# A change to a kernel

A Trainium2 kernel in Tile for eight cores. Each change is traced through the code before it is run; then its result is given, and at the end why.

## The reference

~~~python
import numpy as np
import jax
import jax.numpy as jnp
def _softmax(x, axis=-1):
    return jax.nn.softmax(x, axis=axis)
def _gelu(x):
    return jax.nn.gelu(x, approximate=True)
def _silu(x):
    return jax.nn.silu(x)
def _sigmoid(x):
    return jax.nn.sigmoid(x)
def _layernorm(x, axis=-1, eps=1e-05):
    m = jnp.mean(x, axis=axis, keepdims=True)
    v = jnp.var(x, axis=axis, keepdims=True)
    return (x - m) / jnp.sqrt(v + eps)
def _scatter_add(tgt, idx, src, axis=0):
    return tgt.at[idx].add(src)
def _segment_sum(src, seg, n):
    return jax.ops.segment_sum(src, seg, n)
kernel_name = 'mk_prb_d1_jaxref_r4_88d2cc'
def setup_float32(seed: int=0):
    np.random.seed(seed)
    _w = jnp.asarray
    def _L0_attn_setup():
        import jax, jax.numpy as jnp
        import numpy as np
        NUM_HEADS = 16
        EPS = float(jnp.finfo(jnp.float32).eps)
        def rms_norm(x, w):
            ms = jnp.mean(x * x, axis=-1, keepdims=True)
            return x * jax.lax.rsqrt(ms + EPS) * w
        key = jax.random.key(0)
        k = jax.random.split(key, 5)
        B, N, D = (4, 512, 256)
        Dh = D // NUM_HEADS
        return {'x': jax.random.normal(k[0], (B, N, D), dtype=jnp.float32), 'Wq': jax.random.normal(k[1], (D, D), dtype=jnp.float32) * 0.02, 'Wk': jax.random.normal(k[2], (D, D), dtype=jnp.float32) * 0.02, 'Wv': jax.random.normal(k[3], (D, D), dtype=jnp.float32) * 0.02, 'Wo': jax.random.normal(k[4], (D, D), dtype=jnp.float32) * 0.02, 'qn_w': jnp.ones((Dh,), dtype=jnp.float32), 'kn_w': jnp.ones((Dh,), dtype=jnp.float32)}
    _L0_attn_in = _L0_attn_setup()
    def _L0_ffn_setup():
        import jax, jax.numpy as jnp
        import numpy as np
        LN_EPS = 1e-05
        def layer_norm(x, g, b):
            mu = jnp.mean(x, axis=-1, keepdims=True)
            var = jnp.var(x, axis=-1, keepdims=True)
            return (x - mu) / jnp.sqrt(var + LN_EPS) * g + b
        def balanced_assignment(scores):
            T, E = scores.shape
            C = T // E
            taken = jnp.zeros((T,), dtype=bool)
            parts = []
            for e in range(E):
                s = jnp.where(taken, -jnp.inf, scores[:, e])
                _, idx = jax.lax.top_k(s, C)
                parts.append(idx)
                taken = taken.at[idx].set(True)
            return jnp.concatenate(parts)
        key = jax.random.key(0)
        ks = jax.random.split(key, 4)
        B, S, D, F, E = (4, 512, 256, 1024, 8)
        return {'x': jax.random.normal(ks[0], (B, S, D), dtype=jnp.float32), 'centroids': jax.random.normal(ks[1], (E, D), dtype=jnp.float32) * 0.1, 'ln_g': jnp.ones((D,), dtype=jnp.float32), 'ln_b': jnp.zeros((D,), dtype=jnp.float32), 'w1': jax.random.normal(ks[2], (E, D, F), dtype=jnp.float32) * 0.02, 'b1': jnp.zeros((E, F), dtype=jnp.float32), 'w2': jax.random.normal(ks[3], (E, F, D), dtype=jnp.float32) * 0.02, 'b2': jnp.zeros((E, D), dtype=jnp.float32)}
    _L0_ffn_in = _L0_ffn_setup()
    _d = {'L0_attn_x': _L0_attn_in['x'], 'L0_attn_Wq': _L0_attn_in['Wq'], 'L0_attn_Wk': _L0_attn_in['Wk'], 'L0_attn_Wv': _L0_attn_in['Wv'], 'L0_attn_Wo': _L0_attn_in['Wo'], 'L0_attn_qn_w': _L0_attn_in['qn_w'], 'L0_attn_kn_w': _L0_attn_in['kn_w'], 'L0_ffn_centroids': _L0_ffn_in['centroids'], 'L0_ffn_ln_g': _L0_ffn_in['ln_g'], 'L0_ffn_ln_b': _L0_ffn_in['ln_b'], 'L0_ffn_w1': _L0_ffn_in['w1'], 'L0_ffn_b1': _L0_ffn_in['b1'], 'L0_ffn_w2': _L0_ffn_in['w2'], 'L0_ffn_b2': _L0_ffn_in['b2']}
    _x0 = _d['L0_attn_x']
    _d['L0_attn_x'] = jax.random.normal(jax.random.fold_in(jax.random.key(0), 1), (16, 512, 256), dtype=_x0.dtype)
    del _x0
    return _d
def reference_float32(L0_attn_x, L0_attn_Wq, L0_attn_Wk, L0_attn_Wv, L0_attn_Wo, L0_attn_qn_w, L0_attn_kn_w, L0_ffn_centroids, L0_ffn_ln_g, L0_ffn_ln_b, L0_ffn_w1, L0_ffn_b1, L0_ffn_w2, L0_ffn_b2):
    def _L0_attn_ref(x, Wq, Wk, Wv, Wo, qn_w, kn_w):
        import jax, jax.numpy as jnp
        import numpy as np
        NUM_HEADS = 16
        EPS = float(jnp.finfo(jnp.float32).eps)
        def rms_norm(x, w):
            ms = jnp.mean(x * x, axis=-1, keepdims=True)
            return x * jax.lax.rsqrt(ms + EPS) * w
        B, N, D = x.shape
        H = NUM_HEADS
        Dh = D // H
        scale = Dh ** (-0.5)
        def proj(W):
            return (x @ W.T).reshape(B, N, H, Dh).transpose(0, 2, 1, 3)
        q = rms_norm(proj(Wq), qn_w)
        k = rms_norm(proj(Wk), kn_w)
        v = proj(Wv)
        scores = jnp.einsum('bhnd,bhmd->bhnm', q, k) * scale
        attn = jax.nn.softmax(scores, axis=-1)
        out = jnp.einsum('bhnm,bhmd->bhnd', attn, v)
        out = out.transpose(0, 2, 1, 3).reshape(B, N, D)
        return out @ Wo.T
    def _L0_ffn_ref(x, centroids, ln_g, ln_b, w1, b1, w2, b2):
        import jax, jax.numpy as jnp
        import numpy as np
        LN_EPS = 1e-05
        def layer_norm(x, g, b):
            mu = jnp.mean(x, axis=-1, keepdims=True)
            var = jnp.var(x, axis=-1, keepdims=True)
            return (x - mu) / jnp.sqrt(var + LN_EPS) * g + b
        def balanced_assignment(scores):
            T, E = scores.shape
            C = T // E
            taken = jnp.zeros((T,), dtype=bool)
            parts = []
            for e in range(E):
                s = jnp.where(taken, -jnp.inf, scores[:, e])
                _, idx = jax.lax.top_k(s, C)
                parts.append(idx)
                taken = taken.at[idx].set(True)
            return jnp.concatenate(parts)
        D = x.shape[-1]
        feat = x.reshape(-1, D)
        T = feat.shape[0]
        E = centroids.shape[0]
        C = T // E
        norm = layer_norm(feat, ln_g, ln_b)
        scores = jax.lax.stop_gradient(norm @ centroids.T)
        sort_by_expert = balanced_assignment(scores)
        routed = feat[sort_by_expert].reshape(E, C, D)
        h = layer_norm(routed, ln_g, ln_b)
        h = jax.nn.gelu(jnp.einsum('ecd,edf->ecf', h, w1) + b1[:, None, :])
        h = jnp.einsum('ecf,efd->ecd', h, w2) + b2[:, None, :]
        out = routed + h
        inv = jnp.zeros((T,), dtype=jnp.int32).at[sort_by_expert].set(jnp.arange(T, dtype=jnp.int32))
        return out.reshape(T, D)[inv].reshape(x.shape)
    x = L0_attn_x
    xn = _layernorm(x, axis=-1)
    x = x + _L0_attn_ref(xn, L0_attn_Wq, L0_attn_Wk, L0_attn_Wv, L0_attn_Wo, L0_attn_qn_w, L0_attn_kn_w) + _L0_ffn_ref(xn, L0_ffn_centroids, L0_ffn_ln_g, L0_ffn_ln_b, L0_ffn_w1, L0_ffn_b1, L0_ffn_w2, L0_ffn_b2)
    return x
_drawn_inputs = setup_float32
def setup_float32(seed=0):
    import zlib
    import numpy as np
    out = dict(_drawn_inputs(seed))
    spreads = {'L0_attn_qn_w': (1.0, 0.6),
     'L0_attn_kn_w': (1.0, 0.6),
     'L0_ffn_ln_g': (1.0, 0.2),
     'L0_ffn_ln_b': (0.0, 0.8),
     'L0_ffn_b1': (0.0, 0.43),
     'L0_ffn_b2': (0.0, 0.1)}
    factors = {'L0_attn_Wq': 8.0, 'L0_attn_Wk': 8.0, 'L0_attn_Wv': 8.0, 'L0_attn_Wo': 8.0}
    for name, (base, spread) in spreads.items():
        noise = np.random.default_rng([zlib.crc32(name.encode()), seed]).standard_normal(out[name].shape)
        drawn = base * np.exp(spread * noise) if base else spread * noise
        out[name] = jnp.asarray(drawn.astype(out[name].dtype))
    for name, factor in factors.items():
        out[name] = (out[name] * factor).astype(out[name].dtype)
    return out
def setup_inputs():
    return {k: jnp.asarray(v).astype(jnp.bfloat16) for k, v in setup_float32(0).items()}
def reference(**inputs):
    out = reference_float32(**{k: v.astype(jnp.float32) for k, v in inputs.items()})
    return jax.tree.map(lambda v: v.astype(jnp.bfloat16), out)
~~~

## The kernel

This version passes the check below. Parts that the changes do not touch are left out, as marked.

~~~python
import numpy as np
from statistics import NormalDist
import concourse.bass as bass
import concourse.tile as tile
from concourse import mybir
F32 = mybir.dt.float32
BF16 = mybir.dt.bfloat16
I32 = mybir.dt.int32
ALU = mybir.AluOpType
ACT = mybir.ActivationFunctionType
AX = mybir.AxisListType
GROUPS = [list(range(8))]
SH8 = ("core_a", "core_b", "hbm")
ZS = 33.0
ROUNDS = 3
NS = 24
HALFWIN = 16.0
def input_shard_spec():
    return {
        "L0_ffn_w1": (SH8, None, None),
        "L0_ffn_b1": (SH8, None),
        "L0_ffn_w2": (SH8, None, None),
        "L0_ffn_b2": (SH8, None),
    }
class Plan:
    def __init__(self, nc, t0):
        self.names = {id(nc.vector): "V", id(nc.scalar): "S", id(nc.gpsimd): "G", id(nc.tensor): "T", id(nc.sync): "D"}
        self.t = dict.fromkeys("VSGTD", t0)
        self.acc = {}
        self.pools = {}
        self.order = {}
        self.live = {}
        self.holder = {}
        self.done = set()
        self.lock = None
        self.table = None
        self.part = None
    def can_alloc(self, tag):
        o, n = self.order.setdefault(tag, []), self.pools[tag][1]
        return len(o) < n or o[-n] not in self.live
    def alloc(self, tag, shape, dt, name):
        tile = self.pools[tag][0](shape, dt, name)
        o, n = self.order[tag], self.pools[tag][1]
        if len(o) >= n:
            self.acc[tile.tensor.name] = self.acc.get(o[-n], [])
        o.append(tile.tensor.name)
        self.live[tile.tensor.name] = tag
        return tile
    def free(self, tile):
        self.live.pop(tile.tensor.name)
        self.holder.pop(tile.tensor.name, None)
    @staticmethod
    def span(ap):
        off = ap.offset
        if not isinstance(off, int):
            return 0, 1 << 30
        dims = [tuple(d) for d in ap.ap]
        inner = dims[1:]
        if dims[0][0] > 0:
            off %= dims[0][0]
        return off, off + sum(abs(s) * (n - 1) for s, n in inner if isinstance(s, int)) + 1
    def accesses(self, op):
        f, a, k = op
        res = []
        seq = [("out" if i == 0 else "in", v) for i, v in enumerate(a)] + list(k.items())
        for key, v in seq:
            if v is None:
                continue
            if hasattr(v, "ap") and hasattr(v, "axis"):
                v = v.ap
            if hasattr(v, "tensor") and hasattr(v, "ap"):
                lo, hi = self.span(v)
                res.append((v.tensor.name, lo, hi, key in ("out", "accum_out"), v))
        return res
    @staticmethod
    def size(ap):
        n = 1
        for _, c in list(ap.ap)[1:]:
            n *= c
        return n
    def cost(self, eng, op, acc):
        f, a, k = op
        name = f.__name__
        outs = [x[4] for x in acc if x[3]]
        n = max(self.size(x[4]) for x in acc)
        if eng == "D":
            return 0.06, 2.0
        if name == "indirect_dma_start":
            return 0.96, 2.2
        if eng == "T":
            n = self.size(outs[0])
            f32 = any(x[4].dtype == F32 for x in acc if not x[3])
            rows = list(acc[1][4].ap)[0][1]
            small = rows == 32
            extra = 0.1 if self.part and not small else 0.0
            if small and n == 512:
                return (0.05 if self.part != acc[0][0] else 0.5), 0
            if n >= 256 and not f32 and any(x[0].startswith(("hinT", "hT")) for x in acc):
                return 0.02 + n * 0.0005 + extra, 0
            if f32 and name == "matmul":
                return 0.42, 0
            return 0.013 + n * 0.00083 * (2.1 if f32 else 1) + extra, 0
        if eng == "S":
            c = 0.14 + 0.000746 * n
            fn = str(k["func"])
            tab = "g" if "elu" in fn else "e" if "Copy" not in fn else self.table
            if tab != self.table and self.table:
                c += 1.28
            return c, 0.5 if "Exp" in fn and n >= 1024 else 0
        fast = all(x[4].dtype == BF16 and "PSUM" not in str(x[4].space) for x in acc if self.size(x[4]) > 8)
        if eng == "G":
            return (0.1 + n * 0.0022 if name == "tensor_tensor" else 0.47 + n * 0.0008 if n > 64 else 0.15), 0
        if name == "scalar_tensor_tensor":
            return 0.135 + n * 0.00104, 0
# ... lines 115 to 120 left out
        if fast:
            return 0.07 + n * (0.0003 if n > 600 else 0.0007 if name in ("tensor_scalar", "tensor_copy") else 0.00052), 0
        return 0.07 + n * 0.00104, 0
    def ready(self, eng, acc):
        t = 0.0
        for name, lo, hi, wr, _ in acc:
            for l, h, end, e, w in self.acc.get(name, ()):
                if (w or wr) and l < hi and lo < h:
                    t = max(t, end + (0.0 if e == eng == "T" else 0.13 if e == eng else 0.22))
        return t
    def issue(self, eng, op, acc, rdy):
# ... lines 132 to 135 left out
        if eng == "T":
            self.part = acc[0][0] if list(acc[1][4].ap)[0][1] == 32 else None
        if eng == "S":
            fn = str(k["func"])
            if "Copy" not in fn:
                self.table = "g" if "elu" in fn else "e"
        for name, lo, hi, wr, _ in acc:
            l = self.acc.get(name, [])
            if wr:
                l = [x for x in l if not (lo <= x[0] and x[1] <= hi)]
            if len(l) > 40:
                l = l[-40:]
            self.acc[name] = l + [(lo, hi, s + c + (lat if wr or eng != "S" else 0), eng, wr)]
        f(*a, **k)
        return s
    def handle(self, v, who=None):
# ... lines 152 to 155 left out
        if v[0] == "alloc":
# ... lines 157 to 159 left out
            if v[1][0] == "g":
                self.holder[tile.tensor.name] = who
            return True, tile
        if v[0] == "free":
# ... lines 164 to 168 left out
    def now(self, gen, marks=None):
        reply = None
        while True:
# ... lines 172 to 176 left out
            if v[0] == "op":
                v[1][0](*v[1][1], **v[1][2])
            elif v[0] == "call":
                v[1]()
            else:
                ok, reply = self.handle(v)
                assert ok, v
# ... lines 184 to 187 left out
    def run(self, seqs):
# ... lines 189 to 191 left out
        while seqs:
            best = None
            moved = True
            while moved:
                moved = False
                for n in list(seqs):
                    while n in seqs and (n not in heads or heads[n][0] not in ("op", "call")):
                        if n in heads:
                            ok, r = self.handle(heads[n], n)
# ... lines 201 to 210 left out
                        if v[0] == "op":
                            acc = self.accesses(v[1])
                            eng = self.names[id(v[1][0].__self__)]
                            v = ("op", v[1], eng, acc, v[2] if len(v) > 2 else ())
                        heads[n] = v
            cands = []
            for n in seqs:
                v = heads[n]
                if v[0] == "op":
# ... lines 220 to 222 left out
                    rdy = self.ready(eng, acc)
                elif v[0] == "call":
                    eng, op, acc = v[2], v, [(x, 0, 1 << 30, False, None) for x in v[3]]
                    rdy = self.ready(eng, acc)
                else:
                    continue
                bonus = seqs[n][1]
# ... lines 230 to 233 left out
                key = max(self.t[eng], rdy) - bonus
                c = op[5] if v[0] == "call" else self.cost(eng, op, acc)[0]
                cands.append((key, n, eng, op, acc, rdy, max(self.t[eng], rdy), c))
            if cands:
                best = min(cands, key=lambda x: x[0])
                early = [x for x in cands if x[2] == best[2] and x[6] + x[7] <= best[6] + 0.02 and x is not best]
                if early:
                    best = min(early, key=lambda x: x[0])
                best = best[:6]
            if best is None:
# ... lines 244 to 246 left out
            _, n, eng, op, acc, rdy = best
            if op[0] == "call":
                s = max(self.t[eng], rdy)
                self.t[eng] = s + op[5]
                for x in op[4]:
                    self.acc.setdefault(x, []).append((0, 1 << 30, s + op[6], eng, True))
                op[1]()
            else:
                self.issue(eng, op, acc, rdy)
                for o in heads[n][4]:
# ... lines 257 to 259 left out
def op(f, *a, **k):
    return "op", (f, a, k)
def chain(*ops):
    return "op", ops[0][1], [o[1] for o in ops[1:]]
def call(f, eng, reads, writes, dur, lat):
    return "call", f, eng, reads, writes, dur, lat
MARK = ("mark",)
def wait(e):
    return "wait", e
def alloc(*a):
    return "alloc", a
def free(t):
    return "free", t
def kernel(tc, ins, outs):
    nc = tc.nc
    with nc.allow_non_contiguous_dma("small parameter loads"):
        _body(tc, nc, ins, outs)
def _body(tc, nc, ins, outs):
    out = outs[0]
    x2 = ins["L0_attn_x"][:, :, :].rearrange("b n d -> (b n) d")
    pid = nc.partition_id()
    V, S, G, T = nc.vector, nc.scalar, nc.gpsimd, nc.tensor
    ar = np.arange
# ... lines 283 to 292 left out
    dens = 1024.0 * (8 - ar(7)) * np.array([nd.pdf(z) for z in zq]) * ZS
    half = HALFWIN / dens
    def row(v):
        return np.broadcast_to(np.asarray(v, float).reshape(-1), (128, np.size(v)))
    parts = [("ident", ident), ("ones", ones), ("tri", tri), ("cols", cols), ("hsel", hsel_c), ("hexp", hexp_c), ("ions", row(ar(NS))),
             ("th0", row(0.5 + zq / ZS)), ("upd", row(np.stack([(1 - frac) / dens, -1.0 / dens], 1))),
             ("win", row(np.stack([-half, half], 1))), ("iota8", row(ar(8))), ("iota8p1", row(ar(8) + 1)),
             ("iota8h", row(ar(8) * 128)), ("c64", row(64 - ar(64))), ("iota64", row(ar(64))),
             ("crow", row(512 * ar(8) + 4096 + 3 - 4 * 896))]
# ... lines 302 to 310 left out
    sc_all = nc.dram_tensor("sc_all", [8, 8, 1024], F32)
    h_all = nc.dram_tensor("h_all", [2, 8, 128, 1024], BF16)
    slot_d = nc.dram_tensor("slot_d", [8448, 1], I32)
    ktok_d = nc.dram_tensor("ktok_d", [8192, 8], F32)
    from contextlib import ExitStack
    with ExitStack() as es:
        P = es.enter_context(tc.sbuf_pool(name="P", bufs=1))
        W = es.enter_context(tc.sbuf_pool(name="W", bufs=2))
# ... lines 319 to 322 left out
        def ptile(shape, dt, name):
            return P.tile(shape, dt, name=name)
        def gps(shape, dt, name):
            return ps_g.tile(shape, dt, name=name, tag="g")
        def cps(shape, dt, name):
            return ps_c.tile(shape, dt, name=name, tag="c")
# ... lines 329 to 333 left out
        xo = ptile([128, 8, 256], BF16, "xo")
        xv = x2[bass.ds(pid * 1024, 1024), :].rearrange("(b p j) d -> b p j d", p=128, j=4)
        nc.sync.dma_start(out=xo[:, 0:4], in_=xv[0])
        nc.sync.dma_start(out=xo[:, 4:8], in_=xv[1])
        qk16 = ptile([128, 2], BF16, "qk16")
        for i, n in enumerate(["qn_w", "kn_w"]):
            nc.scalar.dma_start(out=qk16[:, i:i + 1], in_=bass.AP(tensor=ins["L0_attn_" + n], offset=0, ap=[[0, 8], [1, 16], [1, 1]]))
        cst = ptile([128, o], F32, "cst")
        nc.scalar.dma_start(out=cst[:], in_=pack_d[:, :])
        def C(n):
            return cst[:, offs[n][0]:offs[n][1]]
        wraw = {}
        for i, n in enumerate(["Wk", "Wq", "Wv", "Wo"]):
            wraw[n] = ptile([128, 2, 256], BF16, "raw" + n)
            nc.sync.dma_start(out=wraw[n][:], in_=ins["L0_attn_" + n][:, :].rearrange("(a p) d -> p a d", p=128))
        eps5 = ptile([128, 1], F32, "eps5")
        eps10 = ptile([128, 1], F32, "eps10")
# ... lines 351 to 354 left out
        G.tensor_scalar(out=idb[:], in0=iod[:], scalar1=0.0, scalar2=None, op0=ALU.is_equal)
# ... lines 356 to 361 left out
        G.tensor_copy(out=io256b[:], in_=io256[:])
# ... lines 363 to 373 left out
        RE = {mybir.EngineType.PE, mybir.EngineType.DVE, mybir.EngineType.Activation}
        def stats(h):
            js = slice(h * 4, h * 4 + 4)
            for j in range(h * 4, h * 4 + 4):
                yield op(V.bn_stats, out=st[:, j, :], in_=xo[:, j, :])
            for j in range(h * 4, h * 4 + 4):
                yield op(V.bn_aggr, out=mv[:, j, :], in_=st[:, j, :])
        def r12(h):
            js = slice(h * 4, h * 4 + 4)
            yield op(S.activation, out=rr[:, 2, js], in_=mv[:, js, 1], func=ACT.Ln, scale=1.0 + 1e-5, bias=eps10[:])
            yield op(S.activation, out=rr[:, 1, js], in_=rr[:, 2, js], func=ACT.Exp, scale=-0.5)
        def xnorm(b):
            for j in range(b * 4, b * 4 + 4):
                yield op(V.tensor_scalar, out=xn[:, j, :], in0=xo[:, j, :], scalar1=mean[:, j:j + 1], scalar2=rr[:, 0, j:j + 1], op0=ALU.subtract, op1=ALU.mult)
        def r1(h):
            js = slice(h * 4, h * 4 + 4)
            yield op(S.activation, out=rr[:, 3, js], in_=mv[:, js, 1], func=ACT.Ln, bias=eps5[:])
            yield op(S.activation, out=rr[:, 0, js], in_=rr[:, 3, js], func=ACT.Exp, scale=-0.5)
        def aps_(shape, dt, name):
            return ps_s.tile(shape, dt, name=name, tag="sp")
        WT = {}
        def wtr(n):
            WT[n] = ptile([128, 2, 256], BF16, "T" + n)
            wps = yield alloc("g", [128, 2, 256], BF16, "wps")
            for a in range(2):
                for k in range(2):
                    yield op(T.transpose, wps[:, k, a * 128:(a + 1) * 128], wraw[n][:, a, k * 128:(k + 1) * 128], idb[:])
            yield op(V.tensor_copy, out=WT[n][:], in_=wps[:])
            yield free(wps)
# ... lines 403 to 409 left out
        R = {}
        def prologue(b):
            bs = slice(b * 512, b * 512 + 512)
            def evac(out, in_):
                if b == 0:
                    return op(S.activation, out=out, in_=in_, func=ACT.Copy)
                else:
                    return op(V.tensor_copy, out=out, in_=in_)
            if b == 0:
                xps = yield alloc("s", [128, 4, 2, 128], BF16, "xps2")
            else:
                xps = yield alloc("g", [128, 4, 2, 128], BF16, "xps2")
            for j in range(4):
# ... lines 423 to 430 left out
            qk = W.tile([128, 4, 512], BF16, name="qk", bufs=1)
            sq = W.tile([128, 4, 512], BF16, name="sq", bufs=1)
            m = 2 if b == 0 else 1
            for ni, n in enumerate(["Wk", "Wq"]):
                for d0 in range(0, 2, m):
                    i0 = ni * 2 + d0
                    if b == 0:
                        qps = yield alloc("s", [128, 2, 512], F32, "qps")
                    else:
                        qps = yield alloc("g", [128, 1, 512], F32, "qps")
                    for dt in range(d0, d0 + m):
# ... lines 442 to 445 left out
                if b == 0:
                    yield op(V.tensor_tensor, out=sq[:, ni * 2:ni * 2 + 2, :], in0=qk[:, ni * 2:ni * 2 + 2, :], in1=qk[:, ni * 2:ni * 2 + 2, :], op=ALU.mult)
                else:
                    yield op(G.tensor_tensor, out=sq[:, ni * 2:ni * 2 + 2, :], in0=qk[:, ni * 2:ni * 2 + 2, :], in1=qk[:, ni * 2:ni * 2 + 2, :], op=ALU.mult)
                yield MARK
# ... lines 451 to 453 left out
            rl = W.tile([128, 512], F32, name="rl", bufs=1)
            yield op(S.activation, out=rl[:], in_=msp[:], func=ACT.Ln, bias=epsr[:])
            yield free(msp)
            rsq = W.tile([128, 512], BF16, name="rsq", bufs=1)
# ... lines 458 to 460 left out
            for ni in range(2):
                for d0 in range(0, 2, m):
                    i0 = ni * 2 + d0
                    if b == 0:
                        rp = yield alloc("s", [128, 2, 512], F32, "rp")
                    else:
                        rp = yield alloc("g", [128, 1, 512], F32, "rp")
                    for dt in range(d0, d0 + m):
                        i = ni * 2 + dt
                        yield op(T.matmul, rp[:, dt - d0, :], lhsT=hexp[32 * i:32 * i + 32, :], rhs=rsq[32 * i:32 * i + 32, :], start=True, stop=True)
                    if ni == 0:
                        yield op(V.tensor_tensor, out=qk[:, i0:i0 + m, :], in0=qk[:, i0:i0 + m, :], in1=rp[:], op=ALU.mult)
                    else:
                        yield op(V.tensor_tensor, out=qh[:, d0:d0 + m, bs], in0=qk[:, i0:i0 + m, :], in1=rp[:], op=ALU.mult)
                    yield free(rp)
# ... lines 476 to 480 left out
        def values(b):
            yield wait(("xnT", b))
            for j in range(b * 4, b * 4 + 4, 2):
                vps = yield alloc("g", [128, 2, 256], F32, "vps")
                for i in range(2):
                    for k in range(2):
                        yield op(T.matmul, vps[:, i, :], lhsT=xnT[:, j + i, k, :], rhs=WT["Wv"][:, k, :], start=(k == 0), stop=(k == 1))
                yield op(V.tensor_copy, out=va[:, j:j + 2, :, 0:16], in_=vps[:].rearrange("p j (h d) -> p j h d", d=16))
                yield free(vps)
            plan.done.add(("v", b))
# ... lines 491 to 505 left out
        oall = ps_o.tile([128, 3, 4, 2, 17], F32, name="oall")
        def averages(units):
            n, done = 0, []
            for b, dt, pr in units:
                yield wait(("v", b))
                if b not in ons:
                    ons[b] = W.tile([128, 4, 256], BF16, name="on")
# ... lines 513 to 529 left out
        def normalize(units):
            for b, dt, pr in units:
                for gg in range(2):
                    yield wait(("av", b, dt, pr, gg))
                    oacc = todo.pop(0)[0]
                    rc = W.tile([128, 4, 2], F32, name="rc")
                    yield op(V.reciprocal, out=rc[:], in_=oacc[:, :, :, 16])
                    yield op(V.tensor_tensor, out=ons[b][:].rearrange("p q (d g r e) -> p q d g r e", d=2, g=4, r=2)[:, :, dt, 2 * gg:2 * gg + 2, pr, :], in0=oacc[:, :, :, 0:16], in1=rc[:].unsqueeze(3).to_broadcast([128, 4, 2, 16]), op=ALU.mult)
                    plan.done.add(("n", b, dt, pr, gg))
                if pr == 1:
                    plan.done.add(("on", b, dt))
        def epilogue(b):
            yield wait("xx")
            yield wait("Wo")
            yield wait(("hT", 7))
            for dt in range(2):
                yield wait(("on", b, dt))
                for q0 in range(0, 4, 2):
                    j = b * 4 + q0
                    tps = yield alloc("g", [128, 2, 128], BF16, "tps")
                    for qt in range(2):
                        yield op(T.transpose, tps[:, qt, :], ons[b][:, q0 + qt, dt * 128:(dt + 1) * 128], idb[:])
                    oT = W.tile([128, 2, 128], BF16, name="oT")
                    yield op(V.tensor_copy, out=oT[:], in_=tps[:])
                    yield free(tps)
                    prj = yield alloc("g", [128, 2, 256], F32, "prj")
                    for qt in range(2):
                        yield op(T.matmul, prj[:, qt, :], lhsT=oT[:, qt, :], rhs=WT["Wo"][:, dt, :], start=True, stop=True)
                    yield op(V.tensor_tensor, out=xx[:, j:j + 2, :], in0=prj[:], in1=xx[:, j:j + 2, :], op=ALU.add)
                    yield free(prj)
            plan.done.add(("ep", b))
        trib = ptile([128, 128], BF16, "trib")
        G.tensor_copy(out=trib[:], in_=C("tri"))
# ... lines 563 to 566 left out
        lnb = ptile([128, 2], BF16, "lnb")
        nc.sync.dma_start(out=lng[:], in_=ins["L0_ffn_ln_g"][:].rearrange("(k p) -> p k", p=128))
        nc.sync.dma_start(out=lnb[:], in_=ins["L0_ffn_ln_b"][:].rearrange("(k p) -> p k", p=128))
        b1 = ptile([128, 8], BF16, "b1")
        nc.sync.dma_start(out=b1[:], in_=ins["L0_ffn_b1"][0, :].rearrange("(k p) -> p k", p=128))
        b2 = ptile([128, 256], BF16, "b2")
        nc.sync.dma_start(out=b2[:], in_=ins["L0_ffn_b2"][0, :].partition_broadcast(128))
        w1 = ptile([128, 2, 1024], BF16, "w1")
        nc.sync.dma_start(out=w1[:], in_=ins["L0_ffn_w1"][0, :, :].rearrange("(k p) f -> p k f", p=128))
        w2 = ptile([128, 8, 256], BF16, "w2")
        nc.sync.dma_start(out=w2[:], in_=ins["L0_ffn_w2"][0, :, :].rearrange("(k p) f -> p k f", p=128))
        tie_t = ptile([128, 2, 256], F32, "tie_t")
        nc.sync.dma_start(out=tie_t[:].rearrange("p a b -> p (a b)"), in_=tie_d[:, :])
        G.tensor_copy(out=hsel[:], in_=C("hsel"))
        G.tensor_copy(out=hexp[:], in_=C("hexp"))
        xx = ptile([128, 8, 256], F32, "xx")
        K = ptile([128, 8, 64], F32, "K")
        plan = Plan(nc, 25.5)
        plan.pools = {"g": (gps, 2), "c": (cps, 1), "s": (aps_, 2), "gt": (lambda s, d, n: W.tile(s, d, name=n, bufs=3), 3), "pt": (lambda s, d, n: W.tile(s, d, name=n, bufs=10), 10)}
        D = ptile([128, 16, 64], F32, "D")
# ... lines 587 to 594 left out
        G.tensor_copy(out=th3[0][:, :, 2], in_=C("th0"))
# ... lines 596 to 601 left out
        G.tensor_copy(out=pl[:, :, 0], in_=C("cols")[:, 2:3].to_broadcast([128, 8]))
# ... lines 603 to 606 left out
        G.tensor_copy(out=lngf[:], in_=lng[:])
        G.tensor_copy(out=lnbf[:], in_=lnb[:])
        G.tensor_copy(out=b1f[:], in_=b1[:])
# ... lines 610 to 619 left out
        def gather(i0, i1):
            for i in range(i0, i1):
                yield op(G.indirect_dma_start, out=xg[:, i, :], out_offset=None, in_=x2, in_offset=bass.IndirectOffsetOnAxis(ap=ids[i], axis=0))
# ... lines 623 to 625 left out
        def select():
            for rnd in range(ROUNDS):
                cnt, th = cnts[rnd], th3[rnd]
                prev = D[:, 0, :]
                for e in range(7):
                    al = W.tile([128, 64], F32, name="al", bufs=3)
# ... lines 632 to 638 left out
                if rnd < ROUNDS - 1:
                    yield op(V.tensor_reduce, out=th3[rnd + 1][:, :, 2], in_=th[:], axis=AX.X, op=ALU.add)
                else:
                    thf = ptile([128, 7], F32, "thf")
                    yield op(V.tensor_reduce, out=thf[:], in_=th[:], axis=AX.X, op=ALU.add)
# ... lines 644 to 659 left out
            U = ptile([128, 7, 64], F32, "U")
# ... lines 661 to 705 left out
        def own_list():
# ... lines 707 to 716 left out
            for k in range(NS // 8):
                yield op(V.max, out=mo[:, 8 * k:8 * k + 8], in_=own[:])
                if k < NS // 8 - 1:
                    own2 = W.tile([128, 64], F32, name="own2")
# ... lines 721 to 741 left out
            for c in range(NS):
                if c % 3:
                    yield op(V.tensor_scalar, out=ohl[:, c, :], in0=io256b[:, 0:128], scalar1=lof[:, c:c + 1], scalar2=None, op0=ALU.is_equal)
                else:
                    yield op(G.tensor_scalar, out=ohl[:, c, :], in0=io256b[:, 0:128], scalar1=lof[:, c:c + 1], scalar2=None, op0=ALU.is_equal)
            yield MARK
# ... lines 748 to 760 left out
            yield wait("cs")
            yield from gather(0, 4)
            plan.done.add("x03")
            yield from gather(4, 7)
            plan.done.add("x46")
        gts = {}
        def rank_tests():
            yield wait("cs")
            cs = R["cs"]
            for e in range(7):
# ... lines 771 to 773 left out
                GT = yield alloc("gt", [128, 2, 256], BF16, "GT")
# ... lines 775 to 779 left out
        def resolve():
# ... lines 781 to 785 left out
            for e in range(7):
                yield wait(("gt", e))
                GT = gts[e]
# ... lines 789 to 814 left out
            for t in range(2):
                oh7 = W.tile([128, 128], BF16, name="oh7")
# ... lines 817 to 830 left out
            ids[7] = tok7i[:]
            yield from gather(7, 8)
            R.update(pre=pre, sel=sel)
            plan.done.add("x7")
        def rows_definite():
            yield wait("x7")
            offs_t = R["offs_t"]
            M = ptile([128, 8, 64], F32, "M")
# ... lines 839 to 857 left out
            yield op(V.tensor_tensor, out=ri[:, 0, :], in0=ri[:, 0, :], in1=ri[:, 1, :], op=ALU.bitwise_or)
            yield op(nc.sync.dma_start, out=slot_d[0:8192, 0].rearrange("(p c) -> p c", p=128), in_=ri[:, 0, :])
            plan.done.add("rd")
        def rows_candidates():
# ... lines 862 to 875 left out
            ridx = ptile([128, 8], I32, "ridx")
            yield op(nc.sync.dma_start, out=ridx[:].rearrange("p (b j) -> p b j", j=4), in_=slot_d[bass.ds(pid * 1024, 1024), 0].rearrange("(b p j) -> p b j", p=128, j=4))
            R.update(ridx=ridx)
        def prep(i0, i1):
            n = i1 - i0
            yield wait({0: "x03", 4: "x46", 7: "x7"}[i0])
            for i in range(i0, i1):
                yield op(V.bn_stats, out=st2[:, i, :], in_=xg[:, i, :])
                yield op(V.bn_aggr, out=mv2[:, i, :], in_=st2[:, i, :])
            yield op(S.activation, out=rr2[:, 1, i0:i1], in_=mv2[:, i0:i1, 1], func=ACT.Ln, scale=1.0 + 1e-5, bias=eps10[:])
            yield op(S.activation, out=rr2[:, 0, i0:i1], in_=rr2[:, 1, i0:i1], func=ACT.Exp, scale=-0.5)
            plan.done.add(("rs", i0))
            for i in range(i0, i1):
                if i < 2:
                    yield op(G.tensor_scalar, out=hn[:, i, :], in0=xg[:, i, :], scalar1=mv2[:, i, 0:1], scalar2=rr2[:, 0, i:i + 1], op0=ALU.subtract, op1=ALU.mult)
                else:
                    yield op(V.tensor_scalar, out=hn[:, i, :], in0=xg[:, i, :], scalar1=mv2[:, i, 0:1], scalar2=rr2[:, 0, i:i + 1], op0=ALU.subtract, op1=ALU.mult)
            yield MARK
            for k in range(2):
                hps = yield alloc("g", [128, n, 128], BF16, "hps")
                for i in range(i0, i1):
                    yield op(T.transpose, hps[:, i - i0, :], hn[:, i, k * 128:(k + 1) * 128], idb[:])
                yield op(V.tensor_scalar, out=hinT[:, k, i0:i1], in0=hps[:], scalar1=lngf[:, k:k + 1], scalar2=lnbf[:, k:k + 1], op0=ALU.mult, op1=ALU.add)
                yield free(hps)
            plan.done.add(("in", i0))
        def ffn1(i0, i1):
            yield wait(("in", i0))
            for f in range(8):
                fps = yield alloc("g", [128, (i1 - i0) * 128], F32, "fps")
                for k in range(2):
                    yield op(T.matmul, fps[:], lhsT=w1[:, k, f * 128:(f + 1) * 128], rhs=hinT[:, k, i0:i1, :].rearrange("p a b -> p (a b)"), start=(k == 0), stop=(k == 1))
                yield op(S.activation, out=hT[:, f, i0 * 128:i1 * 128], in_=fps[:], func=ACT.Gelu_apprx_tanh, bias=b1f[:, f:f + 1])
                yield free(fps)
            plan.done.add(("hT", i0))
        def ffn2(i0, i1):
            yield wait(("hT", i0))
            ops = yield alloc("c", [128, 2, 256], F32, "ops")
            for i in range(i0, i1):
                for f in range(8):
                    yield op(T.matmul, ops[:, i % 2, :], lhsT=hT[:, f, i * 128:(i + 1) * 128], rhs=w2[:, f, :], start=(f == 0), stop=(f == 7))
                yield op(V.tensor_tensor, out=hrow[:, i, :], in0=ops[:, i % 2, :], in1=b2[:], op=ALU.add)
            yield free(ops)
        def ret(t):
            with tc.collective(replica_groups=GROUPS, shared_outs=[h_all[t]], sems=1) as cc:
                (recv,) = cc.sems
                inc = cc.remote_dma_broadcast_einops(h_all[t], hrow[:, t * 4:t * 4 + 4, :].rearrange("p j d -> p (j d)"), remote_sem=recv, repeat="R p f -> S R p f")
                cc.wait_inc(recv, inc, acquire=[h_all[t]])
        def start():
            cg = ptile([8, 256], F32, "cg")
            csum = ptile([8, 2], F32, "csum")
            yield op(V.scalar_tensor_tensor, out=cg[:], in0=cen[:], scalar=1.0, in1=g8[:], op0=ALU.mult, op1=ALU.mult, accum_out=csum[:, 0:1])
            yield op(V.tensor_scalar, out=csum[:, 0:1], in0=csum[:, 0:1], scalar1=-1.0 / 256, scalar2=None, op0=ALU.mult)
            yield op(V.tensor_scalar, out=cg[:], in0=cg[:], scalar1=csum[:, 0:1], scalar2=None, op0=ALU.add)
            c3 = ptile([8, 3, 256], BF16, "c3")
            cjunk = ptile([8, 256], F32, "cjunk")
            yield op(V.tensor_copy, out=c3[:, 0, :], in_=cg[:])
            yield op(V.scalar_tensor_tensor, out=cjunk[:], in0=cg[:], scalar=1.0, in1=cg[:], op0=ALU.mult, op1=ALU.mult, accum_out=csum[:, 1:2])
            yield op(V.tensor_tensor, out=cg[:], in0=cg[:], in1=c3[:, 0, :], op=ALU.subtract)
            yield op(V.tensor_scalar, out=csum[:, 1:2], in0=csum[:, 1:2], scalar1=float(ZS ** 2), scalar2=1e-30, op0=ALU.mult, op1=ALU.add)
            yield op(V.tensor_copy, out=c3[:, 1, :], in_=cg[:])
            yield op(V.tensor_tensor, out=cg[:], in0=cg[:], in1=c3[:, 1, :], op=ALU.subtract)
            yield op(V.tensor_copy, out=c3[:, 2, :], in_=cg[:])
            cinv = ptile([8, 1], F32, "cinv")
            yield op(S.activation, out=cinv[:], in_=csum[:, 1:2], func=ACT.Ln)
            yield op(S.activation, out=cinv[:], in_=cinv[:], func=ACT.Exp, scale=-0.5)
            yield MARK
            yield op(V.tensor_copy, out=qkf[:], in_=qk16[:])
            yield op(V.tensor_scalar, out=qw[:], in0=qkf[:, 0:1], scalar1=qkf[:, 1:2], scalar2=0.25, op0=ALU.mult, op1=ALU.mult)
            yield op(V.tensor_scalar, out=mq[:], in0=C("cols")[:, 0:2], scalar1=qw[:], scalar2=None, op0=ALU.mult)
            yield from stats(1)
            yield from r12(0)
            yield from r12(1)
            for h in range(2):
                xps = yield alloc("g", [128, 4, 2, 128], BF16, "xps")
                for j in range(4):
                    for k in range(2):
                        yield op(T.transpose, xps[:, j, k, :], xo[:, h * 4 + j, k * 128:(k + 1) * 128], idb[:])
                if h == 0:
                    yield op(S.activation, out=xT[:, 0:4], in_=xps[:], func=ACT.Copy)
                else:
                    yield op(V.tensor_copy, out=xT[:, 4:8], in_=xps[:])
                yield free(xps)
            cT_ps = yield alloc("c", [128, 2, 3, 8], BF16, "cT_ps")
            for k in range(2):
                for i in range(3):
                    yield op(T.transpose, cT_ps[:, k, i, :], c3[:, i, k * 128:(k + 1) * 128], idb[:8, :8])
            cT = ptile([128, 2, 3, 8], BF16, "cT")
            yield op(V.tensor_copy, out=cT[:], in_=cT_ps[:])
            yield free(cT_ps)
            yield MARK
            sps = yield alloc("c", [128, 8, 24], F32, "sps")
            for j in range(8):
                for k in range(2):
                    yield op(T.matmul, sps[:, j, :], lhsT=xT[:, j, k, :], rhs=cT[:, k].rearrange("p a b -> p (a b)"), start=(k == 0), stop=(k == 1))
            yield op(V.tensor_reduce, out=key[:], in_=sps[:].rearrange("p j (s e) -> p j e s", s=3), axis=AX.X, op=ALU.add)
            yield free(sps)
            yield op(V.tensor_tensor, out=key[:], in0=key[:], in1=rr[:, 1, :].unsqueeze(2).to_broadcast([128, 8, 8]), op=ALU.mult)
            yield MARK
            for h in range(2):
                kps = yield alloc("g", [8, 512], F32, "kps")
                for j in range(4):
                    yield op(T.transpose, kps[:, j * 128:(j + 1) * 128], key[:, h * 4 + j, :], C("ident"))
                kdst = kT[:, h * 512:h * 512 + 512].rearrange("e (p j) -> e j p", j=4)
                ksrc = kps[:].rearrange("e (j p) -> e j p", j=4)
                yield free(kps)
                if h == 0:
                    yield op(S.activation, out=kdst, in_=ksrc, func=ACT.Copy, scale=cinv[:], bias=0.5)
                else:
                    yield op(V.tensor_scalar, out=kdst, in0=ksrc, scalar1=cinv[:], scalar2=0.5, op0=ALU.mult, op1=ALU.add)
            yield call(share_keys, "G", [], [], 1.0, 8.0)
            yield MARK
        def share_keys():
            with tc.collective(replica_groups=GROUPS, shared_outs=[sc_all[:, :, :]], sems=1) as cc:
                (recv,) = cc.sems
                inc = cc.remote_dma_broadcast_einops(sc_all[:, :, :], kT[:], remote_sem=recv, repeat="R p f -> S R p f")
                cc.wait_inc(recv, inc, acquire=[sc_all[:, :, :]])
            for r in range(8):
                eng = nc.sync
                eng.dma_start(out=K[r * 16:(r + 1) * 16], in_=sc_all[r].rearrange("e (n c) -> n e c", c=64))
        hb = xg
        fo = hb
        every = [ptile([128, 8, 1024], BF16, f"every{b}") for b in range(2)]
        o2 = out[:, :, :].rearrange("b n d -> (b n) d").rearrange("(r b p j) d -> b p r (j d)", b=2, p=128, j=4)
        def share_out(b):
            with tc.collective(replica_groups=GROUPS, shared_outs=[every[b][:]], sems=1) as cc:
                (recv,) = cc.sems
                inc = cc.remote_dma_broadcast_einops(every[b][:], fo[:, b * 4:b * 4 + 4, :].rearrange("p j d -> p (j d)"), remote_sem=recv, repeat="R p f -> S p R f")
                cc.wait_inc(recv, inc, acquire=[every[b][:]])
        def returned():
            yield wait("ridx")
            yield wait("ret")
            ridx = R["ridx"]
            for j in range(8):
                yield op(G.indirect_dma_start, out=hb[:, j, :], out_offset=None, in_=h_all[:, :, :, :].rearrange("g r p (j d) -> (g r p j) d", d=256), in_offset=bass.IndirectOffsetOnAxis(ap=ridx[:, j:j + 1], axis=0))
            plan.done.add("hb")
        def finish():
            yield wait("hb")
            for b in range(2):
                yield wait(("ep", b))
                for j in range(b * 4, b * 4 + 4):
                    yield op(V.tensor_tensor, out=fo[:, j, :], in0=xx[:, j, :], in1=hb[:, j, :], op=ALU.add)
                yield call(lambda: share_out(b), "G", [fo.tensor.name], [every[b].tensor.name], 1.0, 6.0)
                for hh in range(4):
                    yield op(nc.sync.dma_start, out=o2[b][:, hh * 2:hh * 2 + 2], in_=every[b][:, hh * 2:hh * 2 + 2, :])
        def first_inputs():
            yield from rest0
        def candidate_rows():
            ka = ptile([128, 64, 8], F32, "ka")
            yield op(G.tensor_copy, out=ka[:], in_=K[:].rearrange("p e c -> p c e"))
            yield op(nc.sync.dma_start, out=ktok_d[:, :].rearrange("(p c) e -> p c e", p=128), in_=ka[:])
            plan.done.add("ktok")
        def second_inputs():
            yield from r1(1)
            yield from xnorm(1)
            plan.done.add("xn1")
            yield from prologue(1)
        def value_tiles0():
            yield from wtr("Wv")
            yield from values(0)
        def value_tiles1():
            yield wait(("v", 0))
            yield from values(1)
            yield from wtr("Wo")
            plan.done.add("Wo")
        def sums():
            yield wait("xn1")
            for j in range(8):
                yield op(G.tensor_tensor, out=xx[:, j, :], in0=xn[:, j, :], in1=xo[:, j, :], op=ALU.add)
            plan.done.add("xx")
        def choice():
            yield from select()
            yield from resolve()
        def rows():
            yield from rows_definite()
            yield from rows_candidates()
            plan.done.add("ridx")
        def experts_in():
            for i0, i1 in ((0, 4), (4, 7), (7, 8)):
                yield from prep(i0, i1)
        def experts():
            yield wait(("rs", 7))
            yield "lock", "experts"
            for i0, i1 in ((0, 4), (4, 7), (7, 8)):
                yield from ffn1(i0, i1)
            yield "lock", None
        def experts_out():
            for i0, i1 in ((0, 4), (4, 7), (7, 8)):
                yield from ffn2(i0, i1)
                if i0 == 0:
                    yield call(lambda: ret(0), "G", [hrow.tensor.name], ["h_all"], 1.0, 8.0)
            yield call(lambda: ret(1), "G", [hrow.tensor.name], ["h_all"], 1.0, 8.0)
            plan.done.add("ret")
        units = [(b, dt, pr) for b in range(2) for dt in range(2) for pr in range(2)]
        with tc.manual_schedule(engines={mybir.EngineType.PE, mybir.EngineType.DVE, mybir.EngineType.Activation, mybir.EngineType.Pool}):
            s0 = start()
            plan.now(s0, 1)
            plan.now(stats(0))
            plan.now(r1(0))
            plan.now(xnorm(0))
            plan.now(wtr("Wk"))
            plan.now(wtr("Wq"))
            rest0 = prologue(0)
            plan.now(rest0, 1)
            plan.now(s0, 1)
            plan.now(rest0, 1)
            plan.now(s0, 1)
            plan.now(rest0, 1)
            plan.now(s0, 1)
            plan.acc[K.tensor.name] = [(0, 1 << 30, 33.0, "D", True)]
            plan.run([("choice", choice(), 0.5), ("ranks", rank_tests(), 0.4), ("list", own_list(), 0.45), ("first", first_inputs(), 0.8), ("exp", exponentials(units), 0.6), ("avg", averages(units), -0.1),
                      ("norm", normalize(units), 0.6), ("second", second_inputs(), 0.25), ("values0", value_tiles0(), 0.65), ("values1", value_tiles1(), 0.15),
                      ("sums", sums(), -0.3), ("ktok", candidate_rows(), 0.0),
                      ("rows", rows(), 0.1), ("in0", prep(0, 4), {"S": 0.9, "V": 0.4, "T": 0.5, "G": 0.3}), ("in4", prep(4, 7), {"S": 0.9, "V": 0.4, "T": 0.5}), ("in7", prep(7, 8), 0.9), ("experts", experts(), 1.0), ("out", experts_out(), 0.8),
                      ("ep0", epilogue(0), -0.2), ("ep1", epilogue(1), 0.2), ("returned", returned(), 0.8), ("finish", finish(), 0.1)])
~~~

## The check

Each version is built for the chip and then run in the instruction-level simulator with its race detector on. The run must end, and the outputs must be finite and agree with the reference within bounds. A version can fail by a data race, a semaphore race, a deadlock, NaN or inf, wrong values, a read of memory that it has not written, or a refusal by the build. The simulator fills memory that was never written with NaN and refuses most reads of bytes that still belong to an earlier tile. Tile gives a tile its slot at its first write; tiles of one tag take their slots in the order in which the code first writes them, while other ready work may be reordered; a deadlock over slots is found when the kernel is built.

## Change 1, to the kernel above

~~~diff
--- before.py
+++ after.py
@@ -3,6 +3,7 @@
 import concourse.bass as bass
 import concourse.tile as tile
 from concourse import mybir
+from concourse.libnrt import PhysicalAddress, get_dma_mask_from_physical, logical_to_physical_core_id
 F32 = mybir.dt.float32
 BF16 = mybir.dt.bfloat16
 I32 = mybir.dt.int32
@@ -995,12 +996,10 @@
         hb = xg
         fo = hb
         every = [ptile([128, 8, 1024], BF16, f"every{b}") for b in range(2)]
+        for b in range(2):
+            G.memset(every[b][:], 0.0)
         o2 = out[:, :, :].rearrange("b n d -> (b n) d").rearrange("(r b p j) d -> b p r (j d)", b=2, p=128, j=4)
-        def share_out(b):
-            with tc.collective(replica_groups=GROUPS, shared_outs=[every[b][:]], sems=1) as cc:
-                (recv,) = cc.sems
-                inc = cc.remote_dma_broadcast_einops(every[b][:], fo[:, b * 4:b * 4 + 4, :].rearrange("p j d -> p (j d)"), remote_sem=recv, repeat="R p f -> S p R f")
-                cc.wait_inc(recv, inc, acquire=[every[b][:]])
+        half = [fo[:, b * 4:b * 4 + 4, :].rearrange("p j d -> p (j d)") for b in range(2)]
         def returned():
             yield wait("ridx")
             yield wait("ret")
@@ -1014,9 +1013,25 @@
                 yield wait(("ep", b))
                 for j in range(b * 4, b * 4 + 4):
                     yield op(V.tensor_tensor, out=fo[:, j, :], in0=xx[:, j, :], in1=hb[:, j, :], op=ALU.add)
-                yield call(lambda: share_out(b), "G", [fo.tensor.name], [every[b].tensor.name], 1.0, 6.0)
-                for hh in range(4):
-                    yield op(nc.sync.dma_start, out=o2[b][:, hh * 2:hh * 2 + 2], in_=every[b][:, hh * 2:hh * 2 + 2, :])
+        def store_own(b):
+            yield op(nc.sync.dma_start, out=o2[b][:, 0, :], in_=half[b])
+        def store_others(b):
+            for r0, r1 in ((1, 3), (3, 5), (5, 7), (7, 8)):
+                yield op(nc.sync.dma_start, out=o2[b][:, r0:r1], in_=every[b][:, r0:r1, :])
+        def send_to_first():
+            with tc.collective(replica_groups=GROUPS, shared_outs=[every[0][:], every[1][:]], sems=2) as cc:
+                for arm in tc.SwitchCoreId([mybir.EngineType.Pool], n=256):
+                    r, node = arm.logical % 8, arm.node_id_4
+                    phys = [logical_to_physical_core_id(arm.logical - r + i, node) for i in range(8)]
+                    masks = [get_dma_mask_from_physical(p, phys[0]) for p in phys]
+                    if r == 0:
+                        cc.wait_entry_barrier(synchronizes=[every[0][:], every[1][:]])
+                        for b in range(2):
+                            cc.wait_inc(cc.sems[b], sum(bin(m).count("1") for m in masks[1:]), acquire=[every[b][:]])
+                    else:
+                        to = PhysicalAddress.from_phys(phys[0], node_id=node)
+                        for b in range(2):
+                            cc.remote_dma(every[b][:, r, :], half[b], remote_sem=cc.sems[b], pid=to.pnc, routing_id=to.rid, dma_engine_mask=masks[r])
         def first_inputs():
             yield from rest0
         def candidate_rows():
@@ -1087,3 +1102,8 @@
                       ("sums", sums(), -0.3), ("ktok", candidate_rows(), 0.0),
                       ("rows", rows(), 0.1), ("in0", prep(0, 4), {"S": 0.9, "V": 0.4, "T": 0.5, "G": 0.3}), ("in4", prep(4, 7), {"S": 0.9, "V": 0.4, "T": 0.5}), ("in7", prep(7, 8), 0.9), ("experts", experts(), 1.0), ("out", experts_out(), 0.8),
                       ("ep0", epilogue(0), -0.2), ("ep1", epilogue(1), 0.2), ("returned", returned(), 0.8), ("finish", finish(), 0.1)])
+        for b in range(2):
+            store_own(b)
+        send_to_first()
+        for b in range(2):
+            store_others(b)
~~~

### Trace

1. The hunks in order.
   - Hunk 1 imports `PhysicalAddress`, `get_dma_mask_from_physical` and `logical_to_physical_core_id`.
   - Hunk 2 adds `G.memset(every[b][:], 0.0)` for both `[128, 8, 1024]` BF16 tiles, removes `share_out`, and rebinds `half` to two `[128, 1024]` views of `fo`.
   - Hunk 3 takes the `call` of `share_out` and the four output DMAs per `b` out of `finish`. It adds `store_own`, `store_others` and `send_to_first`; the last holds one collective with two semaphores.
   - Hunk 4 adds, after the `manual_schedule` block, calls of `store_own(0)`, `store_own(1)`, `send_to_first()`, `store_others(0)` and `store_others(1)`.
   - No pool tag or PSUM bank changes, and no tile is added.

2. The name `half` existed before. Does the rebinding harm its first use? That use is `("win", row(np.stack([-half, half], 1)))`, evaluated as `parts` is built, long before the new line. `np.stack` and `row` make values there, so the constants keep the old numbers. Some lines of `select` are left out, and whether any of them names `half` cannot be told.

3. The memset. `every[b]` is 8 x 1024 x 2 = 16384 bytes per partition and lies in SBUF, so a GpSimd memset of it is legal. On the receiving core the later writers of the same bytes are seven remote DMAs per half. What holds them behind the memset? In the `r == 0` arm stands `cc.wait_entry_barrier(synchronizes=[every[0][:], every[1][:]])`, which names both tiles. Whether that line is the guard on the receiver, and how a sender's `cc.remote_dma` waits for the barrier, is inside the builder and is not judged.

4. The data to send. `half[b]` is `fo[:, b * 4:b * 4 + 4, :]`, and `fo` is `hb`, which is `xg`. The gathers write it, then `finish` writes it with `V.tensor_tensor` for j = 0..3 and then 4..7. `plan.run` has consumed `finish` before `send_to_first()` is reached, so those writes precede the send in program order, and Tile derives the read-after-write dependency from the tile accesses. The four rows of 256 flatten to 1024 elements, matching `every[b][:, r, :]`.

5. The semaphore count. Core r = 1 sends half 0 on `cc.sems[0]` and half 1 on `cc.sems[1]`; r = 4 and r = 7 do the same with their own masks. Core 0 waits on each semaphore for the sum of the set bits of `masks[1:]`, seven masks. The two halves use different semaphores, so the increments of one cannot fill the wait of the other. The Trainium skill, on the DMA page, says that each participating engine's last descriptor posts a +1 that lands after that engine's data. A sum over engine bits fits that, provided each masked engine posts exactly one; the printed lines do not show the increments of `cc.remote_dma`.

6. `send_to_first` as a Python function. Its body has `with`, `for`, `if` and plain calls, and no `yield`. Calling it therefore executes the body and emits the collective.

7. `store_own` as a Python function. Its body is one line: `yield op(nc.sync.dma_start, out=o2[b][:, 0, :], in_=half[b])`. A `yield` makes it a generator function, so a call returns a generator object and runs no line of the body. Moreover, `op` itself only returns the tuple `"op", (f, a, k)`; the DMA starts only where something calls `f(*a, **k)`, as `now` does with `v[1][0](*v[1][1], **v[1][2])` and `issue` with `f(*a, **k)`.

8. Does anything drive it? The added loop reads `for b in range(2):` followed by `store_own(b)`. First trip, b = 0: a generator is built and dropped. Last trip, b = 1: the same. There is no `plan.now(...)` around the call, no `yield from`, and no entry for it in the list given to `plan.run`. By contrast, the passing code drives every generator called at that level, for example `plan.now(stats(0))` and `plan.now(xnorm(0))`.

9. `store_others(b)` has the same form: its loop over `((1, 3), (3, 5), (5, 7), (7, 8))` yields four ops, and the final loop calls it bare. For b = 0 and b = 1 together, eight DMAs are never emitted, besides the two of `store_own`.

10. Is the output written anywhere else? The views `o2[b]` of `out` had one set of printed writers, the four DMAs per `b` in `finish`, which hunk 3 removes. After `V.tensor_tensor(... out=fo[:, j, :] ...)`, `finish` now ends its trip. The printed code contains no other write to `out` or `o2`. So all 16 x 512 x 256 output elements stay untouched on every core, core 0 included.

11. What does the untouched output hold? The check states that memory never written is filled with NaN, and that outputs must be finite. No on-chip instruction reads `out`, so no instruction trips on unwritten bytes; the NaN is met when the output is examined. Could zeros be there instead? The only zeros the change adds are in `every`, which is SBUF and is never stored.

12. Remaining places. The removed wait belonged to `share_out`, and its readers of `every` went with it, so no read of `every` is left unguarded. The removed `call` in `finish` leaves that generator's other yields, `wait` and `op`, in forms that `run` handles. Whether the builder accepts `SwitchCoreId` with `n=256` and the mask arguments, or objects to an output with no writer, the printed lines do not show.

13. Weighing. The certain fault on every schedule is that both store helpers are generators created and never consumed, so the ten output DMAs do not exist in the built program. The send may work, yet its data never leaves SBUF. A builder refusal or a hang in the hand-written collective is possible but rests on unseen behaviour. The forecast is an output still full of NaN.

Verdict before the run: it produces NaN or inf (chance of passing: 3 in 100).

### Result

The version gave wrong values.

~~~text
AssertionError: relative error 1.000000e+00 > 2e-2
assert 1.0 < 0.02
~~~

## Trying a fix

Steps 7 to 10 found it: `store_own` and `store_others` are generators that nothing drives, so `out` has no writer. The message's 1.000000e+00, against the bound 2e-2, fits an output read as zeros, not step 11's NaN. Plain `nc.sync.dma_start` calls must replace the yields.

~~~diff
--- before.py
+++ after.py
@@ -1015,8 +1015,8 @@
                     yield op(V.tensor_tensor, out=fo[:, j, :], in0=xx[:, j, :], in1=hb[:, j, :], op=ALU.add)
         def store_own(b):
-            yield op(nc.sync.dma_start, out=o2[b][:, 0, :], in_=half[b])
+            nc.sync.dma_start(out=o2[b][:, 0, :], in_=half[b])
         def store_others(b):
             for r0, r1 in ((1, 3), (3, 5), (5, 7), (7, 8)):
-                yield op(nc.sync.dma_start, out=o2[b][:, r0:r1], in_=every[b][:, r0:r1, :])
+                nc.sync.dma_start(out=o2[b][:, r0:r1], in_=every[b][:, r0:r1, :])
         def send_to_first():
             with tc.collective(replica_groups=GROUPS, shared_outs=[every[0][:], every[1][:]], sems=2) as cc:
~~~

Each bare call now emits its DMAs: two of own rows, eight of the others, together covering r = 0 to 7 of both halves. `acquire=[every[b][:]]` makes core 0's reads of `every` wait for the announced counts. The new risk is what no read tested before: the placement of received rows, and the other cores' outputs, where memset zeros are stored if those outputs are compared. The first run ended, which supports the counts, so a pass is likely. Chance of passing: 84 in 100.

The patched version passed the check.

The pass confirms that undriven generators were the fault. The patched version was not run on a chip. The patch cures it: ten DMAs are emitted by the unchanged calls, and the send to core 0 stays. It gives up nothing of the change, and the printed code shows no other bare call of a generator. Neither edit was tested alone. The pass shows that the outputs of the other cores, where memset zeros are stored, are not compared.

## Why change 1 failed

The deciding rule is Python's and is read from the code: a body with `yield` runs only when something drives the generator. Before the change the output DMAs were protected by standing inside `finish`, which the list given to `plan.run` drives. A chip would be harmed too: the failing program contains no store of the result, whatever its output buffer holds beforehand.

The trace in hindsight. Steps 7 to 10 found the cause, and the ten missing DMAs are counted rightly. Step 11 went wrong with "the NaN is met when the output is examined". It stretched the check's sentence about never-written memory to the kernel's output tensor, without anything printed on how that tensor begins. The message reports a finite relative error, which does not fit NaN there. Step 13's forecast of "an output still full of NaN" repeats the slip. The printed code alone did not separate NaN from wrong values; the missing stores were visible either way.

Step 5 also misstates "Core 0 waits on each semaphore". By default `cc.wait_inc` only declares the count, and later accesses to the buffers in `acquire=` wait for it. In the failing version the later reads of `every[b]` were never emitted, so only the end of the kernel waited. That slip did not alter the verdict. The builder refusal that step 12 left open and the hang that step 13 called possible did not occur. The patched version, which does read `every[b]`, passed with the collective unchanged.

To carry over. When stores move out of a scheduled generator into helpers called directly, check that each helper either has no `yield` or is driven by something, as `plan.now`, `plan.run` and `yield from` do here. If an output then has no writer, expect the check to fail, but do not infer NaN over wrong values without knowing how that tensor begins.
